# A change to a kernel

A Trainium2 kernel in Tile. Each change is traced through the code before it is run; then its result is given, and at the end why.

## The inputs

The reference program's inputs, by name, type and shape:

~~~text
x: float32 [8, 512, 256]
cond_1024: float32 [8, 256]
mask_BxS_bk1: bool [8, 512]
L0_cond_Wq: float32 [256, 256]
L0_cond_bq: float32 [256]
L0_cond_Wk: float32 [256, 256]
L0_cond_bk: float32 [256]
L0_cond_Wv: float32 [256, 256]
L0_cond_bv: float32 [256]
L0_cond_Wo: float32 [256, 256]
L0_cond_bo: float32 [256]
L0_cond_Wln1: float32 [256, 512]
L0_cond_bln1: float32 [512]
L0_cond_Wln2: float32 [256, 512]
L0_cond_bln2: float32 [512]
L0_cond_W1: float32 [256, 1024]
L0_cond_b1: float32 [1024]
L0_cond_W2: float32 [1024, 256]
L0_cond_b2: float32 [256]
L1_cond_W_mod: float32 [256, 1536]
L1_cond_b_mod: float32 [1536]
L1_cond_W_qkv: float32 [256, 3072]
L1_cond_W_out: float32 [1024, 256]
L1_cond_b_out: float32 [256]
L1_cond_W1: float32 [256, 1024]
L1_cond_b1: float32 [1024]
L1_cond_W2: float32 [1024, 256]
L1_cond_b2: float32 [256]
L2_cond_qkv_w: float32 [768, 256]
L2_cond_qkv_b: float32 [768]
L2_cond_proj_w: float32 [256, 256]
L2_cond_proj_b: float32 [256]
L2_cond_fc1_w: float32 [1024, 256]
L2_cond_fc1_b: float32 [1024]
L2_cond_fc2_w: float32 [256, 1024]
L2_cond_fc2_b: float32 [256]
L2_cond_ada_w: float32 [1536, 256]
L2_cond_ada_b: float32 [1536]
L3_cond_norm1_w: float32 [256]
L3_cond_norm1_b: float32 [256]
L3_cond_norm2_w: float32 [256]
L3_cond_norm2_b: float32 [256]
L3_cond_adaln1_W: float32 [256, 768]
L3_cond_adaln1_b: float32 [768]
L3_cond_adaln2_W: float32 [256, 768]
L3_cond_adaln2_b: float32 [768]
L3_cond_in_proj_W: float32 [256, 1024]
L3_cond_conv_w: float32 [512, 1, 4]
L3_cond_conv_b: float32 [512]
L3_cond_x_proj_W: float32 [512, 80]
L3_cond_dt_proj_W: float32 [16, 512]
L3_cond_dt_proj_b: float32 [512]
L3_cond_A_log: float32 [512, 32]
L3_cond_Dp: float32 [512]
L3_cond_out_proj_W: float32 [512, 256]
L3_cond_w1: float32 [256, 384]
L3_cond_w2: float32 [256, 384]
L3_cond_w3: float32 [384, 256]
~~~

## The kernel

This version passes the check below. Parts that the changes do not touch are left out, as marked.

~~~python
from contextlib import ExitStack
import concourse.bass as bass
import concourse.tile as tile
from concourse import mybir
from concourse._compat import with_exitstack
F32 = mybir.dt.float32
U8 = mybir.dt.uint8
AF = mybir.ActivationFunctionType
ALU = mybir.AluOpType
AX = mybir.AxisListType
PSUM = bass.MemoryType.PSUM
B, L, D = 8, 512, 256
N_STATE, D_IN, DT_RANK = 32, 512, 16
N_Q, N_G = D_IN // 32, N_STATE // 4
NEG = 1.0e9
C_ID, C_MEAN, C_EM, C_E32, C_E64 = 0, 128, 256, 384, 896
C_BASE, C_END = 256, 1408
# ... lines 18 to 24 left out
VEC = {}
for _n, _k in _VECS:
    VEC[_n] = (sum(k for _, k in VEC.values()), _k)
N_VEC = sum(k for _, k in _VECS)
class Cfg:
    def __init__(self, layer, hd, pad, n_groups, eps, gelu, mods):
        self.layer, self.hd, self.pad, self.n_groups = layer, hd, pad, n_groups
        self.hpc = 128 // pad
        self.nh = 4 * self.hpc
        self.qscale = float(hd) ** -0.5
        self.eps, self.gelu = eps, gelu
        self.sh1, self.sc1, self.g1, self.sh2, self.sc2, self.g2 = mods
# ... lines 37 to 41 left out
def run_interleaved(*gens):
    live = list(gens)
    while live:
        live = [g for g in live if next(g, "end") != "end"]
def paced(gen, n, first=0):
    yield from (None for _ in range(first))
    turns = 0.0
    for _ in gen:
# ... lines 50 to 54 left out
def dit_mamba_kernel(ctx: ExitStack, tc: tile.TileContext, t, out):
    nc = tc.nc
    cpool = ctx.enter_context(tc.tile_pool(name="cpool", bufs=1))
    base = cpool.tile([128, C_BASE], F32, tag="base", name="base")
    nc.sync.dma_start(base, t["cst"][:, 0:C_BASE])
    ident = base[:, C_ID : C_ID + 128]
    mean_w = base[:, C_MEAN : C_MEAN + 128]
    vec = cpool.tile([128, N_VEC], F32, tag="vec", name="vec")
    nc.sync.dma_start(vec, t["vec"])
    eps_t = {}
    for e in (1e-5, 1e-6):
        eps_t[e] = cpool.tile([128, 1], F32, tag=f"eps{e}", name="eps_t")
        nc.vector.memset(eps_t[e], e)
    def vcol(name, i):
        o, k = VEC[name]
# ... lines 70 to 76 stand in the diff
    cT = cpool.tile([128, 2, B], F32, tag="cT", name="cT")
    sT = cpool.tile([128, 2, B], F32, tag="sT", name="sT")
    sc3 = [cpool.tile([128, 2, B], F32, tag=f"sc3{i}", name="sc3") for i in range(2)]
    sh3 = [cpool.tile([128, 2, B], F32, tag=f"sh3{i}", name="sh3") for i in range(2)]
    def use_exp_ln():
        with tc.high_priority():
            tc.keep_in_program_order(nc.scalar.preload_act_table_set("natural_log_exp_and_others"))
    def layernorm(x, sc, sh, eps, hpool, tmp, ps, sq_tag="sq", fine=False):
        mu = ps()
        for k in range(2):
            nc.tensor.matmul(mu, mean_w, x[:, k, :], start=k == 0, stop=k == 1)
        if fine:
            yield None
        h = hpool.tile([128, 2, L], F32, tag="h", name="h")
        nc.vector.tensor_tensor(h, x, mu[:, None, :].to_broadcast([128, 2, L]), ALU.subtract)
        yield None
        sq = tmp.tile([128, 2, L], F32, tag=sq_tag, name="sq")
        nc.scalar.activation(sq, h, AF.Square)
        if fine:
            yield None
        var = ps()
        for k in range(2):
            nc.tensor.matmul(var, mean_w, sq[:, k, :], start=k == 0, stop=k == 1)
        yield None
        r = tmp.tile([128, L], F32, tag="rstd", name="rstd")
        nc.scalar.activation(r, var, AF.Ln, bias=eps_t[eps])
        nc.scalar.activation(r, r, AF.Exp, scale=-0.5)
        yield None
        nc.gpsimd.tensor_tensor(h, h, r[:, None, :].to_broadcast([128, 2, L]), ALU.mult)
        for k in range(2):
            nc.gpsimd.tensor_scalar(h[:, k, :], h[:, k, :], sc(k), sh(k), ALU.mult, ALU.add)
        yield h
    def col(tile_, c0, b):
        return lambda k: tile_[:, c0 + k, b : b + 1]
# ... lines 111 to 132 stand in the diff
                nc.scalar.dma_start(
                    w, t[f"wmod{l}"][:, c0 : c0 + half * 128].rearrange("(k p) m -> p k m", p=128)
                )
                for m in range(half):
                    o = (i * half + m) * B
                    for k in range(2):
                        nc.tensor.matmul(
                            mp[:, o : o + B], w[:, k, m * 128 : (m + 1) * 128], src[:, k, :],
                            start=k == 0, stop=k == 1,
                        )
            o = VEC[f"bmod{l}"][0]
            nc.vector.tensor_tensor(
                modT[l],
                mp[:, 0 : n * B].rearrange("p (m b) -> p m b", b=B),
                vec[:, o : o + n, None].to_broadcast([128, n, B]),
                ALU.add,
            )
            for c0 in (0, 4) if l == 0 else (2, 8):
# ... lines 151 to 226 stand in the diff
                for g in range(cfg.n_groups):
                    units.append(Unit(len(units), cfg, b, g))
# ... lines 229 to 387 stand in the diff
                        ss[j], u.qT[r, c, qt * 128 : (qt + 1) * 128], u.kT[r, c, :], start=True, stop=True
                    )
                for j in range(4):
                    i = 32 * j + 17
                    nc.vector.tensor_reduce(
# ... lines 393 to 465 stand in the diff
            y = apool.tile([128, L], F32, tag="y", name="y")
            nc.scalar.activation(y, p, AF.Identity, bias=vcol(bias, m))
# ... lines 468 to 522 stand in the diff
        mh = mctx.enter_context(tc.tile_pool(name="mh", bufs=1))
        scr = mctx.enter_context(tc.tile_pool(name="scr", bufs=2, space=bass.MemoryType.DRAM))
        ps_m = mctx.enter_context(tc.tile_pool(name="ps_m", bufs=1, space=PSUM))
        def bank():
            return ps_m.tile([128, L], F32, tag="bank", name="bank")
        def load(name, shape, tag):
            w = mp_.tile(shape, F32, tag=tag, name="w_" + tag)
            nc.sync.dma_start(w, t[name].rearrange("(k p) m -> p k m", p=128))
            return w
        w_in = load("w_in", [128, 2, 1024], "w_in")
        w_x = load("w_x", [128, 4, 80], "w_x")
# ... lines 534 to 562 left out
        st = {}
        def chunks(n, product, take):
            for c in range(n):
                p = product(c)
                yield
                take(c, p)
                yield
        def dense(w, src, n_k):
            def product(c):
                p = bank()
                for k in range(n_k):
                    nc.tensor.matmul(
                        p, w[:, k, c * 128 : (c + 1) * 128], src[:, k, :], start=k == 0, stop=k == n_k - 1
                    )
                return p
            return product
# ... lines 579 to 585 stand in the diff
                ):
                    yield
                xp = mp_.tile([128, 4, L + 6], F32, tag="xp", name="xp")
                st["xp"] = xp
                nc.gpsimd.memset(xp[:, :, 0:3], 0.0)
                nc.gpsimd.memset(xp[:, :, L + 3 : L + 6], 0.0)
                zs = m2.tile([128, 4, L], F32, tag="zs", name="zs")
                st["zs", b] = zs
                yield from chunks(
                    8, dense(w_in, h, 2),
# ... lines 596 to 626 left out
            def step(c):
                p = bank()
                nc.tensor.matmul(
                    p, w_dt[64:80, c * 128 : (c + 1) * 128], bcd[64:80, :], start=True, stop=True
                )
                return p
            p = step(0)
            yield
            for c in range(4):
# ... lines 636 to 655 left out
                for src, dst in ((dt, dt_s), (uc, ud_s)):
                    dst.append(scr.tile([128, L], F32, tag="du", name="du_s", bufs=16))
# ... lines 658 to 660 left out
        def post3(b, xs):
            x = st.pop(("x", b))
            def add(gate):
                def take(m, p):
                    nc.vector.scalar_tensor_tensor(
                        x[:, m, :], p, modT[3][:, gate + m, b : b + 1], x[:, m, :], ALU.mult, ALU.add
                    )
# ... lines 668 to 695 left out
        def recur(b, rev, ys):
            u, ud, dt_s, ud_s, bc_s = st.pop(("in", b, rev))
            def spread(q):
                rep = []
                for name, s in (("dtr", dt_s), ("ur", ud_s)):
                    rt = mp_.tile([128, L], F32, tag=name, name=name, bufs=2 if name == "ur" else 3)
                    src = s[q // 4][32 * (q % 4) : 32 * (q % 4) + 32, :]
# ... lines 703 to 708 left out
            src = bc_s.rearrange("(i g n) t -> i n g t", i=2, n=4)
# ... lines 710 to 725 left out
            def rows(q):
                return slice(32 * (q % 4), 32 * (q % 4) + 32)
# ... lines 728 to 747 left out
            def take(c):
                if rev:
                    nc.vector.tensor_tensor(ys[:, c, :], st["zs", b][:, c, :], yc[c], ALU.mult)
                else:
                    nc.scalar.copy(ys[:, c, :], yc[c])
            def sums(k):
# ... lines 754 to 762 left out
                for i in range(2):
                    nc.tensor.matmul(
                        yc[c][r, :], r32, h[:, i, :], start=False, stop=gp == n_p - 1 and i == 1,
                        tile_position=(0, r.start),
# ... lines 767 to 791 left out
        mctx.enter_context(
            tc.manual_schedule(
                engines={nc.tensor.engine, nc.vector.engine, nc.scalar.engine, nc.gpsimd.engine}
# ... lines 795 to 798 left out
        after = iter(())
# ... lines 800 to 814 left out
    def pad_heads(w, axis, hd=16, pad=32):
# ... lines 816 to 831 left out
    q2 = a["L2_cond_qkv_w"].T
# ... lines 833 to 870 left out
    vec = np.zeros((128, N_VEC), f)
# ... lines 872 to 902 left out
~~~

## The check

Each version is built for the chip and then run in the instruction-level simulator with its race detector on. The run must end, and the outputs must be finite and agree with the reference within bounds. A version can fail by a data race, a semaphore race, a deadlock, NaN or inf, wrong values, a read of memory that it has not written, or a refusal by the build. The simulator fills memory that was never written with NaN and refuses most reads of bytes that still belong to an earlier tile. Tile gives a tile its slot at its first write; tiles of one tag take their slots in the order in which the code first writes them, while other ready work may be reordered; a deadlock over slots is found when the kernel is built.

## Change 1, to the kernel above

~~~diff
--- before.py
+++ after.py
@@ -70,7 +70,9 @@
         assert i < k
         return vec[:, o + i : o + i + 1]
     dram = ctx.enter_context(tc.tile_pool(name="dram", bufs=1, space=bass.MemoryType.DRAM))
-    x_mid = [dram.tile([D, L], F32, tag=f"xm{b}", name="x_mid") for b in range(B)]
+    x_mid = {
+        (l, b): dram.tile([D, L], F32, tag=f"xm{l}_{b}", name="x_mid") for l in range(3) for b in range(B)
+    }
     modT = []
     for l, n in enumerate((8, 12, 12, 12)):
         modT.append(cpool.tile([128, n, B], F32, tag=f"mod{l}", name="modT"))
@@ -111,22 +113,19 @@
     with ExitStack() as actx:
         apool = actx.enter_context(tc.tile_pool(name="apool", bufs=1))
         a2 = actx.enter_context(tc.tile_pool(name="a2", bufs=2))
-        ps = actx.enter_context(tc.tile_pool(name="ps", bufs=8, space=PSUM))
-        def bank(name="bank"):
-            return ps.tile([128, L], F32, tag="s", name=name)
-        xb = [apool.tile([128, 2, L], F32, tag=f"x{b}", name="xt") for b in range(B)]
-        def load_x(b):
-            nc.sync.dma_start(
-                xb[b], t["xT"][:, b * L : (b + 1) * L].rearrange("(k p) n -> p k n", p=128)
-            )
+        ps = actx.enter_context(tc.tile_pool(name="ps", bufs=1, space=PSUM))
+        def score_bank():
+            return ps.tile([128, L], F32, tag="s", name="s", bufs=6)
+        def dense_bank():
+            return ps.tile([128, L], F32, tag="d", name="d")
         nc.sync.dma_start(cT, t["cT"].rearrange("(k p) n -> p k n", p=128))
         nc.scalar.activation(sT, cT, AF.Silu)
         use_exp_ln()
         def modulation(l):
             n = modT[l].shape[1]
-            mp = bank()
             src = cT if l == 0 else sT
             half = n // 2
+            mp = dense_bank()
             for i in range(2):
                 w = apool.tile([128, 2, half * 128], F32, tag="g", name="wmod")
                 c0 = i * half * 128
@@ -151,76 +150,107 @@
                 nc.vector.tensor_scalar(
                     modT[l][:, c0 : c0 + 2, :], modT[l][:, c0 : c0 + 2, :], 1.0, None, ALU.add
                 )
-        one17 = apool.tile([128, 1], F32, tag="one17", name="one17")
-        nc.vector.tensor_reduce(one17, ident.rearrange("p (j d) -> p d j", d=32)[:, 17, :], AX.X, ALU.add)
-        for l in (0, 2):
-            o, n = VEC[f"bk{l}"]
-            nc.vector.tensor_tensor(
-                vec[:, o : o + n], vec[:, o : o + n], one17.to_broadcast([128, n]), ALU.add
-            )
-        modulation(0)
-        load_x(0)
+        def late_modulations():
+            for l in range(1, 4):
+                modulation(l)
+            for i, (w, bias, s0, h0) in enumerate((("n1w", "n1b", 2, 0), ("n2w", "n2b", 8, 6))):
+                ow, ob = VEC[w][0], VEC[bias][0]
+                bw = vec[:, ow : ow + 2, None].to_broadcast([128, 2, B])
+                bb = vec[:, ob : ob + 2, None].to_broadcast([128, 2, B])
+                s = modT[3][:, s0 : s0 + 2, :]
+                nc.vector.tensor_tensor(sc3[i], s, bw, ALU.mult)
+                nc.vector.tensor_tensor(sh3[i], s, bb, ALU.mult)
+                nc.vector.tensor_tensor(sh3[i], sh3[i], modT[3][:, h0 : h0 + 2, :], ALU.add)
+        x_of = {}
+        def load_x(l, b):
+            x = apool.tile([128, 2, L], F32, tag="x", name="x", bufs=5)
+            src = x_mid[l - 1, b] if l else t["xT"][:, b * L : (b + 1) * L]
+            nc.sync.dma_start(x, src.rearrange("(k p) n -> p k n", p=128))
+            x_of[l, b] = x
         W = {}
+        def real(a):
+            return a.rearrange("p (h r) -> p h r", r=32)[:, :, 0:16]
         def load_attn(cfg, g=0):
             l = cfg.layer
-            n = 1536 if l == 1 else 1280
-            w = apool.tile([128, 2, n], F32, tag="wqkv", name="wqkv")
             src = t[f"wqkv{l}"].rearrange("(k p) m -> p k m", p=128)
-            for i in range(3):
-                o, m = i * 512, min(512, n - i * 512)
-                o_src = i * 1024 + g * 512 if l == 1 else o
-                nc.sync.dma_start(w[:, :, o : o + m], src[:, :, o_src : o_src + m])
-            W["qkv"] = w
-            if l != 1:
+            w = apool.tile([128, 2, 1536 if l == 1 else 768], F32, tag="wqkv", name="wqkv")
+            if l == 1:
+                for i in range(3):
+                    o = i * 1024 + g * 512
+                    nc.sync.dma_start(w[:, :, i * 512 : (i + 1) * 512], src[:, :, o : o + 512])
+            else:
+                for i in range(2):
+                    pad = a2.tile([128, 2, L], F32, tag="p", name="pad", bufs=4)
+                    nc.sync.dma_start(pad, src[:, :, i * 512 : (i + 1) * 512])
+                    for k in range(2):
+                        dst = w[:, k, i * 256 : (i + 1) * 256].rearrange("p (h r) -> p h r", r=16)
+                        nc.gpsimd.tensor_copy(dst, real(pad[:, k, :]))
+                nc.sync.dma_start(w[:, :, 512:768], src[:, :, 1024:1280])
                 bv = apool.tile([128, D], F32, tag="bv", name="bv")
                 nc.sync.dma_start(bv, t[f"bv{l}"].to_broadcast([128, D]))
                 W["bv"] = bv
+            W["qkv"] = w
         def load_out(cfg):
             l = cfg.layer
-            nco = 4 * cfg.n_groups
-            for name, shape, tag in (
-                (f"wo{l}", [128, nco, D], "wo"),
-                (f"w1{l}", [128, 2, 1024], "w1"),
-                (f"w2{l}", [128, 8, D], "w2"),
-            ):
+            wo = apool.tile([128, 8 if l == 1 else 2, D], F32, tag="wo", name="w_wo")
+            if l == 1:
+                nc.sync.dma_start(wo, t["wo1"].rearrange("(k p) m -> p k m", p=128))
+            else:
+                for k in range(2):
+                    for j in range(8):
+                        o = (8 * k + j) * 32
+                        nc.sync.dma_start(wo[16 * j : 16 * j + 16, k, :], t[f"wo{l}"][o : o + 16, :])
+            W["wo"] = wo
+            for name, shape, tag in ((f"w1{l}", [128, 2, 1024], "w1"), (f"w2{l}", [128, 8, D], "w2")):
                 w = apool.tile(shape, F32, tag=tag, name="w_" + tag)
                 nc.sync.dma_start(w, t[name].rearrange("(k p) m -> p k m", p=128))
                 W[tag] = w
+        load_x(0, 0)
         load_attn(CFGS[0])
-        acst = apool.tile([128, C_END - C_BASE], F32, tag="acst", name="acst")
-        nc.sync.dma_start(acst, t["cst"][:, C_BASE:C_END])
-        def cst(col0, i, n):
-            o = col0 - C_BASE + i
-            return acst[:, o : o + n]
-        for b in range(1, 3):
-            load_x(b)
+        modulation(0)
+        e64 = apool.tile([8, L], F32, tag="e64", name="e64")
+        nc.sync.dma_start(e64, t["cst"][0:8, C_E64:C_END])
+        e32 = a2.tile([128, 2, L], F32, tag="p", name="e32", bufs=4)
+        nc.sync.dma_start(e32[0:16, 0, :], t["cst"][0:16, C_E32:C_E64])
+        e16 = apool.tile([16, D], F32, tag="e16", name="e16")
+        nc.vector.tensor_copy(e16.rearrange("p (h r) -> p h r", r=16), real(e32[0:16, 0, :]))
+        load_x(0, 1)
         load_out(CFGS[0])
-        for b in range(3, B):
-            load_x(b)
-        for l in range(1, 4):
-            modulation(l)
-        for i, (w, bias, s0, h0) in enumerate((("n1w", "n1b", 2, 0), ("n2w", "n2b", 8, 6))):
-            ow, ob = VEC[w][0], VEC[bias][0]
-            bw = vec[:, ow : ow + 2, None].to_broadcast([128, 2, B])
-            bb = vec[:, ob : ob + 2, None].to_broadcast([128, 2, B])
-            s = modT[3][:, s0 : s0 + 2, :]
-            nc.vector.tensor_tensor(sc3[i], s, bw, ALU.mult)
-            nc.vector.tensor_tensor(sh3[i], s, bb, ALU.mult)
-            nc.vector.tensor_tensor(sh3[i], sh3[i], modT[3][:, h0 : h0 + 2, :], ALU.add)
+        pick = apool.tile([128, 64], F32, tag="pick", name="pick")
+        nc.vector.tensor_copy(pick.rearrange("p (h r) -> p h r", r=16), real(ident))
+        bqk = apool.tile([128, 4, 2], F32, tag="bqk", name="bqk")
+        bank0 = dense_bank()
+        for i, name in enumerate(("bq0", "bk0", "bq2", "bk2")):
+            o = VEC[name][0]
+            src = vec[:, o : o + 4].rearrange("p (k e) -> p e k", e=2)
+            for e in range(2):
+                nc.tensor.matmul(
+                    bank0[64 * e : 64 * e + 64, 2 * i : 2 * i + 2], pick, src[:, e, :], start=True, stop=True,
+                    tile_position=(0, 64 * e),
+                )
+        nc.vector.tensor_copy(bqk.rearrange("p i k -> p (i k)"), bank0[:, 0:8])
+        bqk_of = {0: (0, 1), 2: (2, 3)}
+        qts = [apool.tile([128, 4, L], F32, tag=f"qT{i}", name="qT") for i in range(2)]
+        kts = [apool.tile([128, 4, L], F32, tag=f"kT{i}", name="kT") for i in range(2)]
         vt = [apool.tile([128, 2048], F32, tag=f"vt{i}", name="vt") for i in range(2)]
+        one17 = apool.tile([128, 1], F32, tag="one17", name="one17")
+        nc.vector.tensor_reduce(one17, ident.rearrange("p (j d) -> p d j", d=32)[:, 17, :], AX.X, ALU.add)
+        def clear(i):
+            nc.gpsimd.memset(qts[i], 0.0)
+            nc.gpsimd.memset(kts[i], 0.0)
+            nc.gpsimd.tensor_scalar(kts[i], kts[i], one17, None, ALU.add)
+            nc.gpsimd.memset(vt[i], 0.0)
+            nc.gpsimd.memset(vt[i].rearrange("p (n d) -> p n d", d=32)[:, :, 16:17], 1.0)
         negp = [apool.tile([128, 4, 128], F32, tag=f"negp{i}", name="negp") for i in range(2)]
         for i in range(2):
+            clear(i)
             nc.gpsimd.memset(negp[i], 0.0)
-        def clear_v(v):
-            nc.gpsimd.memset(v, 0.0)
-            nc.gpsimd.memset(v.rearrange("p (n d) -> p n d", d=32)[:, :, 16:17], 1.0)
-        for i in range(2):
-            clear_v(vt[i])
         class Unit:
             def __init__(self, idx, cfg, b, g):
                 self.idx, self.cfg, self.b, self.g = idx, cfg, b, g
                 self.first = b == 0 and g == 0
                 self.last = b == B - 1 and g == cfg.n_groups - 1
+                self.ot = {}
         units = []
         for cfg in CFGS:
             for b in range(B):
@@ -229,159 +259,231 @@
         h_of = {}
         def rows(cfg, j):
             return slice(j * cfg.pad, (j + 1) * cfg.pad)
+        PASS, KEEP = "pass", "keep"
+        class Dense:
+            def __init__(self):
+                self.queues = [[], []]
+                self.turn, self.held, self.taking, self.fresh = 0, None, None, False
+            def take(self):
+                if self.taking:
+                    self.taking()
+                self.taking = None
+            def step(self, i):
+                q = self.queues[i]
+                while q:
+                    r = next(q[0], None)
+                    if r is None:
+                        q.pop(0)
+                        continue
+                    self.held = i if r is KEEP else None
+                    if r is PASS:
+                        return False
+                    if r is not KEEP:
+                        self.taking = r
+                    return True
+                return False
+            def product(self, own=None):
+                self.take()
+                if own and self.held is None:
+                    self.taking = own()
+                    return None
+                if self.held is not None:
+                    self.step(self.held)
+                else:
+                    first = self.turn
+                    self.turn = 1 - first
+                    if not self.step(first):
+                        self.step(1 - first)
+                return own
+            def finish(self, i):
+                while self.queues[i]:
+                    self.take()
+                    if self.held is not None:
+                        self.step(self.held)
+                    elif not self.step(i) and self.queues[i]:
+                        self.step(1 - i)
+                self.take()
+        dense = Dense()
+        def normed(x, sc, sh, eps):
+            mu = dense_bank()
+            for k in range(2):
+                nc.tensor.matmul(mu, mean_w, x[:, k, :], start=k == 0, stop=k == 1)
+            h = a2.tile([128, 2, L], F32, tag="h", name="h")
+            sq = apool.tile([128, 2, L], F32, tag="sq", name="sq")
+            def centre():
+                nc.vector.tensor_tensor(h, x, mu[:, None, :].to_broadcast([128, 2, L]), ALU.subtract)
+                nc.scalar.activation(sq, h, AF.Square)
+            yield centre
+            yield PASS
+            var = dense_bank()
+            for k in range(2):
+                nc.tensor.matmul(var, mean_w, sq[:, k, :], start=k == 0, stop=k == 1)
+            def scale():
+                r = apool.tile([128, L], F32, tag="rstd", name="rstd")
+                nc.scalar.activation(r, var, AF.Ln, bias=eps_t[eps])
+                nc.scalar.activation(r, r, AF.Exp, scale=-0.5)
+                nc.gpsimd.tensor_tensor(h, h, r[:, None, :].to_broadcast([128, 2, L]), ALU.mult)
+                for k in range(2):
+                    nc.gpsimd.tensor_scalar(h[:, k, :], h[:, k, :], sc(k), sh(k), ALU.mult, ALU.add)
+            yield scale
+            yield PASS
+            yield PASS
+            yield h
+        def plain(w, o, src, n):
+            p = dense_bank()
+            for k in range(n):
+                nc.tensor.matmul(p, w[:, k, o : o + 128], src[:, k, :], start=k == 0, stop=k == n - 1)
+            return p
         def prep(u):
             cfg, b, l = u.cfg, u.b, u.cfg.layer
+            if u.g == 0:
+                mod = modT[l]
+                for h in normed(x_of[l, b], col(mod, cfg.sc1, b), col(mod, cfg.sh1, b), cfg.eps):
+                    if callable(h) or h is PASS:
+                        yield h
+                h_of[b] = h
             if l == 1 or (u.first and l > 0):
                 load_attn(cfg, u.g)
-            if u.g == 0:
-                mod = modT[l]
-                for h in layernorm(xb[b], col(mod, cfg.sc1, b), col(mod, cfg.sh1, b), cfg.eps, a2, apool, bank):
-                    yield
-                h_of[b] = h
+            nxt = units[u.idx + 1] if u.idx + 1 < len(units) else None
+            if nxt and nxt.g == 0 and (nxt.cfg.layer, nxt.b) not in x_of:
+                load_x(nxt.cfg.layer, nxt.b)
             h = h_of[b]
             w = W["qkv"]
-            u.qT = a2.tile([128, 4, L], F32, tag="qT", name="qT")
-            u.kT = a2.tile([128, 4, L], F32, tag="kT", name="kT")
+            i2 = u.idx % 2
+            if l == 2 and b < 2:
+                clear(i2)
+            u.qT, u.kT = qts[i2], kts[i2]
+            u.v = vt[i2].rearrange("p (t h d) -> p t h d", t=4, d=cfg.pad)
+            if l == 1:
+                for c in range(4):
+                    p = plain(w, c * 128, h, 2)
+                    yield lambda: nc.vector.tensor_scalar(u.qT[:, c, :], p, cfg.qscale, None, ALU.mult)
+                    p = plain(w, 512 + c * 128, h, 2)
+                    yield lambda: nc.scalar.copy(u.kT[:, c, :], p)
+                for tt in range(4):
+                    p = dense_bank()
+                    for k in range(2):
+                        nc.tensor.matmul(
+                            p, h[:, k, tt * 128 : (tt + 1) * 128], w[:, k, 1024:1536], start=k == 0, stop=k == 1
+                        )
+                    yield lambda: nc.scalar.copy(u.v[:, tt, :, :], p.rearrange("p (h d) -> p h d", d=64))
+                return
             if l == 2:
-                m8 = a2.tile([128, L], U8, tag="m8", name="m8")
+                m8 = apool.tile([128, L], U8, tag="m8", name="m8")
                 nc.sync.dma_start(m8, t["mask"][:, b * L : (b + 1) * L].to_broadcast([128, L]))
                 mq = apool.tile([128, L], F32, tag="mq", name="mq")
                 nc.gpsimd.tensor_scalar(mq, m8, cfg.qscale, 0.0, ALU.mult, ALU.add)
-                mk = apool.tile([1, L], F32, tag="mk", name="mk")
-                nc.gpsimd.tensor_scalar(mk, m8[0:1, :], -1.0, NEG / cfg.qscale, ALU.add, ALU.mult)
-            for c in range(4):
-                pp = []
+                mk = apool.tile([4, L], F32, tag="mk", name="mk")
+                nc.gpsimd.tensor_scalar(mk, m8[0:4, :], -1.0, NEG / cfg.qscale, ALU.add, ALU.mult)
+                for c in range(4):
+                    nc.sync.dma_start(u.qT[16:128:32, c, :], mq[0:4, :])
+                    nc.sync.dma_start(u.kT[16:128:32, c, :], mk)
+            iq, ik = bqk_of[l]
+            def place(dst, k, src):
+                for e in range(2):
+                    for j in range(4):
+                        o = 64 * e + 16 * j
+                        nc.sync.dma_start(dst[32 * j : 32 * j + 16, 2 * k + e, :], src[o : o + 16, :])
+            for k in range(2):
+                p = plain(w, k * 128, h, 2)
+                def queries():
+                    qs = a2.tile([128, L], F32, tag="qks", name="qs", bufs=2)
+                    if l == 0:
+                        nc.vector.tensor_scalar(qs, p, bqk[:, iq, k : k + 1], cfg.qscale, ALU.add, ALU.mult)
+                    else:
+                        nc.vector.scalar_tensor_tensor(qs, p, bqk[:, iq, k : k + 1], mq, ALU.add, ALU.mult)
+                    place(u.qT, k, qs)
+                yield queries
+                p = plain(w, 256 + k * 128, h, 2)
+                def keys():
+                    ks = a2.tile([128, L], F32, tag="qks", name="ks", bufs=2)
+                    nc.scalar.activation(ks, p, AF.Identity, bias=bqk[:, ik, k : k + 1])
+                    place(u.kT, k, ks)
+                yield keys
+            for half in range(2):
+                p = dense_bank()
                 for i in range(2):
-                    p = bank()
-                    pp.append(p)
-                    o = i * 512 + c * 128
-                    masked = l == 2 and i == 1
-                    for k in range(2):
-                        nc.tensor.matmul(
-                            p, w[:, k, o : o + 128], h[:, k, :],
-                            start=k == 0, stop=k == 1 and not masked,
-                        )
-                    if masked:
-                        nc.tensor.matmul(p, cst(C_EM, 0, 128)[0:1, :], mk, start=False, stop=True)
-                pq, pk = pp
-                if l == 0:
-                    nc.vector.tensor_scalar(
-                        u.qT[:, c, :], pq, vcol("bq0", c), cfg.qscale, ALU.add, ALU.mult
-                    )
-                elif l == 1:
-                    nc.vector.tensor_scalar(u.qT[:, c, :], pq, cfg.qscale, None, ALU.mult)
-                else:
-                    nc.vector.scalar_tensor_tensor(
-                        u.qT[:, c, :], pq, vcol("bq2", c), mq, ALU.add, ALU.mult
-                    )
-                if l == 1:
-                    nc.scalar.copy(u.kT[:, c, :], pk)
-                else:
-                    nc.scalar.activation(u.kT[:, c, :], pk, AF.Identity, bias=vcol(f"bk{l}", c))
-                yield
-            v = vt[u.idx % 2]
-            if l == 2 and b < 2:
-                clear_v(v)
-            u.v = v.rearrange("p (t h d) -> p t h d", t=4, d=cfg.pad)
-            nv = 512 if l == 1 else 256
-            for half in range(2):
-                for i in range(2):
-                    p = bank()
                     tt = half * 2 + i
                     for k in range(2):
                         nc.tensor.matmul(
-                            p[:, 0:nv], h[:, k, tt * 128 : (tt + 1) * 128], w[:, k, 1024 : 1024 + nv],
+                            p[:, i * 256 : (i + 1) * 256], h[:, k, tt * 128 : (tt + 1) * 128], w[:, k, 512:768],
                             start=k == 0, stop=k == 1,
                         )
-                    pv = p[:, 0:nv].rearrange("p (h d) -> p h d", d=cfg.hd)
-                    if l == 1:
-                        nc.scalar.copy(u.v[:, tt, :, :], pv)
-                    else:
-                        nc.vector.tensor_tensor(
-                            u.v[:, tt, :, 0 : cfg.hd], pv,
-                            W["bv"].rearrange("p (h d) -> p h d", d=cfg.hd), ALU.add,
-                        )
-                yield
-        ot_of = {}
+                yield lambda: nc.vector.tensor_tensor(
+                    u.v[:, 2 * half : 2 * half + 2, :, 0:16],
+                    p.rearrange("p (t h d) -> p t h d", t=2, d=16),
+                    W["bv"].rearrange("p (h d) -> p h d", d=16)[:, None, :, :].to_broadcast([128, 2, 16, 16]),
+                    ALU.add,
+                )
+        def out_tile():
+            return a2.tile([128, L], F32, tag="ot", name="ot", bufs=12)
         def attend_q(u):
             cfg, nh = u.cfg, u.cfg.nh
-            ot = a2.tile([128, 4, L], F32, tag="ot", name="ot", bufs=3)
-            ot_of[u.b, u.g] = ot
             negm = a2.tile([128, 4, nh], F32, tag="negm", name="negm")
-            sums = a2.tile([128, 4, nh], F32, tag="sums", name="sums")
-            turn, weigh = [], []
-            def transposes(pr):
-                pt = a2.tile([128, 2, L], F32, tag="p", name="pt", bufs=4)
-                for jj in range(2):
-                    tp = bank("tp")
+            u.sums = a2.tile([128, 4, nh], F32, tag="sums", name="sums", bufs=4)
+            pr, pt, o = {}, {}, {}
+            def scores(it):
+                c, qt = divmod(it, 4)
+                ss = [score_bank() for _ in range(2)]
+                for j in range(2):
+                    r = rows(cfg, j)
+                    nc.tensor.matmul(
+                        ss[j], u.qT[r, c, qt * 128 : (qt + 1) * 128], u.kT[r, c, :], start=True, stop=True
+                    )
+                return ss
+            def weights(it, ss):
+                c, qt = divmod(it, 4)
+                pr[it] = a2.tile([128, 2, L], F32, tag="p", name="pr", bufs=4)
+                for j in range(2):
+                    h = 2 * c + j
+                    nm = negm[:, qt, h : h + 1]
+                    nc.vector.tensor_reduce(nm, ss[j], AX.X, ALU.max, negate=True)
+                    nc.scalar.activation(
+                        pr[it][:, j, :], ss[j], AF.Exp, bias=nm, accum_out=u.sums[:, qt, h : h + 1]
+                    )
+            def turned(it):
+                pt[it] = a2.tile([128, 2, L], F32, tag="p", name="pt", bufs=4)
+                p = pr.pop(it)
+                for j in range(2):
+                    tp = score_bank()
                     for kt in range(4):
                         sl = slice(kt * 128, (kt + 1) * 128)
-                        nc.tensor.transpose(tp[:, sl], pr[:, jj, sl], ident)
-                    nc.vector.tensor_copy(pt[:, jj, :], tp)
-                return pt
-            def weighted(c, j0, qt, o, pt):
+                        nc.tensor.transpose(tp[:, sl], p[:, j, sl], ident)
+                    nc.vector.tensor_copy(pt[it][:, j, :], tp)
+            def weigh(it):
+                c, qt = divmod(it, 4)
+                if qt == 0:
+                    o[c] = ps.tile([128, L], F32, tag="o", name="o")
+                p = pt.pop(it)
                 for kt in range(4):
-                    for jj in range(2):
+                    for j in range(2):
                         nc.tensor.matmul(
-                            o[rows(cfg, j0 + jj), qt * 128 : (qt + 1) * 128],
-                            u.v[:, kt, c * cfg.hpc + j0 + jj, :],
-                            pt[:, jj, kt * 128 : (kt + 1) * 128],
-                            start=kt == 0, stop=kt == 3,
+                            o[c][rows(cfg, j), qt * 128 : (qt + 1) * 128], u.v[:, kt, c * 2 + j, :],
+                            p[:, j, kt * 128 : (kt + 1) * 128], start=kt == 0, stop=kt == 3,
                         )
-                if qt == 3 and j0 + 2 == cfg.hpc:
-                    nc.scalar.copy(ot[:, c, :], o)
-            def advance(n_turn, n_weigh):
-                while len(turn) > n_turn:
-                    *at, pr = turn.pop(0)
-                    weigh.append((*at, transposes(pr)))
-                while len(weigh) > n_weigh:
-                    weighted(*weigh.pop(0))
-            for c in range(4):
-                o = bank("o")
-                for j0 in range(0, cfg.hpc, 2):
-                    h0 = c * cfg.hpc + j0
-                    for qt in range(4):
-                        ss = [bank("s") for _ in range(2)]
-                        for jj in range(2):
-                            r = rows(cfg, j0 + jj)
-                            nc.tensor.matmul(
-                                ss[jj], u.qT[r, c, qt * 128 : (qt + 1) * 128], u.kT[r, c, :],
-                                start=True, stop=True,
-                            )
-                        pr = a2.tile([128, 2, L], F32, tag="p", name="pr", bufs=4)
-                        for jj in range(2):
-                            h = h0 + jj
-                            nm = negm[:, qt, h : h + 1]
-                            nc.vector.tensor_reduce(nm, ss[jj], AX.X, ALU.max, negate=True)
-                            nc.scalar.activation(
-                                pr[:, jj, :], ss[jj], AF.Exp, bias=nm, accum_out=sums[:, qt, h : h + 1]
-                            )
-                        advance(0, 1)
-                        turn.append((c, j0, qt, o, pr))
-                        yield
-            advance(0, 0)
-            rec = a2.tile([128, 4, nh], F32, tag="rec", name="rec")
-            nc.vector.reciprocal(rec, sums)
-            p = bank()
-            for qt in range(4):
-                nc.tensor.matmul(
-                    p[0:nh, qt * 128 : (qt + 1) * 128], rec[:, qt, :], ident, start=True, stop=True
-                )
-            recT = apool.tile([nh, L], F32, tag="y", name="recT")
-            nc.vector.tensor_copy(recT, p[0:nh, :])
-            yield
-            for c in range(4):
-                p = bank()
-                nc.tensor.matmul(p, cst(C_E64, c * 128, 128)[0:nh, :], recT, start=True, stop=True)
-                nc.vector.tensor_tensor(ot[:, c, :], ot[:, c, :], p, ALU.mult)
-                yield
+                if qt == 3:
+                    u.ot[c] = out_tile()
+                    nc.scalar.copy(u.ot[c], o[c])
+            for it in range(18):
+                if it < 16:
+                    ss = scores(it)
+                    dense.take()
+                    weights(it, ss)
+                    dense.product()
+                    dense.take()
+                if 0 <= it - 1 < 16:
+                    turned(it - 1)
+                if it >= 2:
+                    weigh(it - 2)
+                if it < 17:
+                    dense.product()
         def attend_k(u):
             cfg = u.cfg
-            ot = a2.tile([128, 4, L], F32, tag="ot", name="ot", bufs=3)
-            ot_of[u.b, u.g] = ot
-            q2 = {}
-            def largest(c, qt):
-                ss = [bank("s") for _ in range(4)]
+            q2, o = {}, {}
+            u.s16 = a2.tile([16, L], F32, tag="s16", name="s16")
+            def largest(n):
+                c, qt = divmod(n, 4)
+                ss = [score_bank() for _ in range(4)]
                 for j in range(4):
                     r = rows(cfg, j)
                     nc.tensor.matmul(
@@ -393,73 +495,67 @@
                         negp[c % 2][:, qt, i : i + 1], ss[j], AX.X, ALU.max, negate=True
                     )
             def extend(c):
-                p = bank()
+                p = dense_bank()
                 for qt in range(4):
                     nc.tensor.transpose(p[:, qt * 128 : (qt + 1) * 128], negp[c % 2][:, qt, :], ident)
                 q2[c] = a2.tile([128, L], F32, tag="q2", name="q2")
-                nc.vector.tensor_tensor(q2[c], u.qT[:, c, :], p, ALU.add)
-            def scores(c, kt):
-                ss = [bank("st") for _ in range(4)]
+                return lambda: nc.vector.tensor_tensor(q2[c], u.qT[:, c, :], p, ALU.add)
+            def weigh(c, kt, pt):
+                if kt == 0:
+                    o[c] = ps.tile([128, L], F32, tag="o", name="o")
+                for j in range(4):
+                    nc.tensor.matmul(
+                        o[c][rows(cfg, j), :], u.v[:, kt, c * 4 + j, :], pt[j // 2][:, j % 2, :],
+                        start=kt == 0, stop=kt == 3
+                    )
+                if kt < 3:
+                    return
+                ot = out_tile()
+                nc.scalar.copy(ot, o[c])
+                if c % 2 == 0:
+                    u.ot[c // 2] = out_tile()
+                for j in range(4):
+                    d = 64 * (c % 2) + 16 * j
+                    nc.sync.dma_start(u.ot[c // 2][d : d + 16, :], ot[32 * j : 32 * j + 16, :])
+                nc.sync.dma_start(u.s16[4 * c : 4 * c + 4, :], ot[16:128:32, :])
+            for n in range(5):
+                largest(n)
+                dense.product()
+                dense.fresh = False
+            own = dense.product(lambda: extend(0))
+            while own:
+                own = dense.product(own)
+            dense.take()
+            late = None
+            for n in range(16):
+                c, i = divmod(n, 4)
+                ss = [score_bank() for _ in range(4)]
                 for j in range(4):
                     r = rows(cfg, j)
                     nc.tensor.matmul(
-                        ss[j], u.kT[r, c, kt * 128 : (kt + 1) * 128], q2[c][r, :], start=True, stop=True
+                        ss[j], u.kT[r, c, i * 128 : (i + 1) * 128], q2[c][r, :], start=True, stop=True
                     )
+                dense.take()
                 pt = [a2.tile([128, 2, L], F32, tag="p", name="pt", bufs=4) for _ in range(2)]
-                for j in range(4):
+                for j in range(3):
                     nc.scalar.activation(pt[j // 2][:, j % 2, :], ss[j], AF.Exp)
-                return pt
-            def weigh(c, kt, o, pt):
-                for j in range(4):
-                    nc.tensor.matmul(
-                        o[rows(cfg, j), :], u.v[:, kt, c * 4 + j, :], pt[j // 2][:, j % 2, :],
-                        start=kt == 0, stop=kt == 3
-                    )
-                if kt == 3:
-                    nc.scalar.copy(ot[:, c, :], o)
-            def divide(c):
-                p = bank()
-                for qt in range(4):
-                    sl = slice(qt * 128, (qt + 1) * 128)
-                    nc.tensor.transpose(p[:, sl], ot[:, c, sl], ident)
-                rec = a2.tile([128, 16], F32, tag="rec", name="rec")
-                nc.vector.reciprocal(rec, p.rearrange("p (n d) -> p n d", d=32)[:, :, 16])
-                yield
-                wide = a2.tile([128, 16, 32], F32, tag="wide", name="wide")
-                nc.gpsimd.tensor_copy(wide, rec[:, :, None].to_broadcast([128, 16, 32]))
-                p = bank()
-                for qt in range(4):
-                    nc.tensor.transpose(
-                        p[:, qt * 128 : (qt + 1) * 128], wide[:, 4 * qt : 4 * qt + 4, :], ident
-                    )
-                nc.vector.tensor_tensor(ot[:, c, :], ot[:, c, :], p, ALU.mult)
-                yield
-            for qt in range(4):
-                largest(0, qt)
-                yield
-            extend(0)
-            late, dividing = None, iter(())
-            for c in range(4):
-                o = bank("o")
-                for i in range(4):
-                    pt = scores(c, i)
-                    if c < 3:
-                        largest(c + 1, i)
-                    if late:
-                        weigh(*late)
-                    late = c, i, o, pt
-                    next(dividing, None)
-                    yield
-                if c < 3:
-                    extend(c + 1)
-                weigh(*late)
-                late = None
-                dividing = divide(c)
-            yield from dividing
-        def attend(u):
-            return attend_q(u) if u.cfg.layer == 1 else attend_k(u)
+                if i == 3 and c < 3:
+                    own = lambda c=c: extend(c + 1)
+                own = dense.product(own)
+                if own:
+                    while own:
+                        own = dense.product(own)
+                dense.take()
+                nc.scalar.activation(pt[1][:, 1, :], ss[3], AF.Exp)
+                if n + 5 < 16:
+                    largest(n + 5)
+                if late:
+                    weigh(*late)
+                late = c, i, pt
+                dense.product()
+            weigh(*late)
         def residual(cfg, b, m, p, bias, gate):
-            x = xb[b]
+            x = x_of[cfg.layer, b]
             if gate is None:
                 nc.vector.scalar_tensor_tensor(x[:, m, :], p, vcol(bias, m), x[:, m, :], ALU.add, ALU.add)
                 return
@@ -468,55 +564,93 @@
             nc.vector.scalar_tensor_tensor(
                 x[:, m, :], y, modT[cfg.layer][:, gate + m, b : b + 1], x[:, m, :], ALU.mult, ALU.add
             )
-        def post(u):
+        def long_product(w, m, srcs, per):
+            p = dense_bank()
+            n = len(srcs)
+            for c in range(n):
+                nc.tensor.matmul(
+                    p, w[:, c, m * 128 : (m + 1) * 128], srcs[c], start=c == 0, stop=c == n - 1
+                )
+                if c % per == per - 1 and c < n - 1:
+                    yield KEEP
+            yield p
+        def post(pair):
+            u = pair[-1]
             cfg, b, l = u.cfg, u.b, u.cfg.layer
             wo, w1, w2 = W["wo"], W["w1"], W["w2"]
-            nco = 4 * cfg.n_groups
+            if l == 1:
+                for v in pair:
+                    rec = a2.tile([128, 4, 8], F32, tag="rec", name="rec")
+                    nc.vector.reciprocal(rec, v.sums)
+                    p = dense_bank()
+                    for qt in range(4):
+                        nc.tensor.matmul(
+                            p[0:8, qt * 128 : (qt + 1) * 128], rec[:, qt, :], ident, start=True, stop=True
+                        )
+                    rt = apool.tile([16, L], F32, tag="recT", name="recT")
+                    yield lambda: nc.vector.tensor_copy(rt[0:8, :], p[0:8, :])
+                    for c in range(4):
+                        p = dense_bank()
+                        nc.tensor.matmul(p, e64[:, c * 128 : (c + 1) * 128], rt[0:8, :], start=True, stop=True)
+                        yield lambda: nc.vector.tensor_tensor(v.ot[c], v.ot[c], p, ALU.mult)
+            else:
+                rt = apool.tile([16, L], F32, tag="recT", name="recT")
+                nc.vector.reciprocal(rt, u.s16)
+                for k in range(2):
+                    p = dense_bank()
+                    nc.tensor.matmul(p, e16[:, k * 128 : (k + 1) * 128], rt, start=True, stop=True)
+                    yield lambda: nc.vector.tensor_tensor(u.ot[k], u.ot[k], p, ALU.mult)
+            srcs = [v.ot[c] for v in pair for c in sorted(v.ot)]
             for m in range(2):
-                p = bank()
-                for c in range(nco):
-                    nc.tensor.matmul(
-                        p, wo[:, c, m * 128 : (m + 1) * 128], ot_of[b, c // 4][:, c % 4, :],
-                        start=c == 0, stop=c == nco - 1,
-                    )
-                residual(cfg, b, m, p, f"bo{l}", cfg.g1)
-            yield
+                for p in long_product(wo, m, srcs, 2):
+                    if p is KEEP:
+                        yield p
+                yield lambda: residual(cfg, b, m, p, f"bo{l}", cfg.g1)
             mod = modT[l]
-            for h in layernorm(xb[b], col(mod, cfg.sc2, b), col(mod, cfg.sh2, b), cfg.eps, a2, apool, bank):
-                yield
-            p2 = [bank("p2") for _ in range(2)]
-            for half in range(2):
-                g = apool.tile([128, 4, L], F32, tag="g", name="g")
-                for i in range(4):
-                    c = half * 4 + i
-                    p = bank()
-                    for k in range(2):
-                        nc.tensor.matmul(
-                            p, w1[:, k, c * 128 : (c + 1) * 128], h[:, k, :], start=k == 0, stop=k == 1
-                        )
-                    nc.scalar.activation(g[:, i, :], p, cfg.gelu, bias=vcol(f"b1{l}", c))
-                use_exp_ln()
-                yield
-                for m in range(2):
-                    for c in range(4):
-                        nc.tensor.matmul(
-                            p2[m], w2[:, half * 4 + c, m * 128 : (m + 1) * 128], g[:, c, :],
-                            start=half == 0 and c == 0, stop=half == 1 and c == 3,
-                        )
-                yield
+            yield PASS
+            for h in normed(x_of[l, b], col(mod, cfg.sc2, b), col(mod, cfg.sh2, b), cfg.eps):
+                if callable(h) or h is PASS:
+                    yield h
+            g = apool.tile([128, 8, L], F32, tag="g", name="g")
+            for c in range(8):
+                p = plain(w1, c * 128, h, 2)
+                if c % 2:
+                    yield lambda: nc.scalar.activation(g[:, c, :], p, AF.Identity, bias=vcol(f"b1{l}", c))
+                else:
+                    yield lambda: nc.vector.tensor_scalar(g[:, c, :], p, vcol(f"b1{l}", c), None, ALU.add)
+            while not dense.fresh:
+                yield PASS
+            nc.scalar.activation(g, g, cfg.gelu)
+            use_exp_ln()
+            yield PASS
+            yield PASS
             for m in range(2):
-                residual(cfg, b, m, p2[m], f"b2{l}", cfg.g2)
-            if l == 2:
-                nc.sync.dma_start(x_mid[b].rearrange("(k p) n -> p k n", p=128), xb[b])
+                for p in long_product(w2, m, [g[:, c, :] for c in range(8)], 2):
+                    if p is KEEP:
+                        yield p
+                yield lambda: residual(cfg, b, m, p, f"b2{l}", cfg.g2)
+            nc.sync.dma_start(x_mid[l, b].rearrange("(k p) n -> p k n", p=128), x_of.pop((l, b)))
             if u.last and l < 2:
                 load_out(CFGS[l + 1])
-        run_interleaved(prep(units[0]))
-        done = iter(())
-        for i, u in enumerate(units):
-            ahead = prep(units[i + 1]) if i + 1 < len(units) else iter(())
-            run_interleaved(done, attend(u), ahead)
-            done = post(u) if u.g == u.cfg.n_groups - 1 else iter(())
-        run_interleaved(done)
+        with tc.manual_schedule(
+            engines={nc.tensor.engine, nc.vector.engine, nc.scalar.engine, nc.gpsimd.engine}
+        ):
+            dense.queues[1].append(prep(units[0]))
+            dense.finish(1)
+            late_modulations()
+            pair = []
+            for i, u in enumerate(units):
+                if i + 1 < len(units):
+                    dense.queues[1].append(prep(units[i + 1]))
+                dense.fresh, dense.turn = True, 1
+                (attend_q if u.cfg.layer == 1 else attend_k)(u)
+                dense.finish(1)
+                pair.append(u)
+                if u.g == u.cfg.n_groups - 1:
+                    dense.queues[0].append(post(pair))
+                    pair = []
+            dense.fresh = True
+            dense.finish(0)
     with ExitStack() as mctx:
         mp_ = mctx.enter_context(tc.tile_pool(name="mp", bufs=1))
         m2 = mctx.enter_context(tc.tile_pool(name="m2", bufs=2))
@@ -579,7 +713,7 @@
         def prep3(b, rev):
             if not rev:
                 x = mp_.tile([128, 2, L], F32, tag="x", name="x", bufs=2)
-                nc.sync.dma_start(x, x_mid[b].rearrange("(k p) n -> p k n", p=128))
+                nc.sync.dma_start(x, x_mid[2, b].rearrange("(k p) n -> p k n", p=128))
                 st["x", b] = x
                 for h in layernorm(
                     x, col(sc3[0], 0, b), col(sh3[0], 0, b), 1e-5, mh, mh, bank, "g3", fine=True
~~~

### Trace

1. Hunks in order.
 - `x_mid` becomes 24 DRAM tiles keyed by (layer, batch).
 - Pool `ps` gets tags "s" (6 banks), "d" (1) and "o" (1). `xb`, eight resident tiles, becomes tag "x" with 5 slots, filled by `load_x`.
 - Weights of layers 0 and 2 are packed to 16 columns per head. `e64`, `e16`, `pick`, `bqk`, fixed `qts`/`kts`, `one17` and `clear` are added.
 - Class `Dense` holds two generator queues and the flags `turn`, `held`, `taking`, `fresh`.
 - `normed`, `prep`, `attend_q`, `attend_k` and `post` are rewritten around it. Tag "ot" has 12 slots; `s16` and `h` have 2; `g` has 1.
 - The driver loop runs under `tc.manual_schedule` for tensor, vector, scalar and gpsimd.
 - `prep3` reads `x_mid[2, b]`.

2. PSUM count: 6 + 1 + 1 = 8 tiles of [128, 512] fp32, each 2 KiB per partition. The Trainium skill's PSUM page gives 8 banks of 2 KiB, so the pool fits exactly. The earlier modulation use of "d" is read out by its `tensor_tensor` before the next `dense_bank()` is written.

3. Can two "d" products be open with the first one's reader emitted later? `product` begins with `self.take()`, which emits the pending reader before any generator is stepped. `finish` also calls `self.take()` at the top of each trip. A KEEP sets `held`, and the next call steps only that queue, so a half-built long product keeps the bank alone. The single bank is safe.

4. Late-binding closures: `yield lambda: ... p` reads `p` and `c` when called. The call comes in `take()` before the generator resumes, so the values are still the current ones. `lambda c=c: extend(c + 1)` binds its own c, and `extend` returns a reader for its local p. This closes.

5. `bqk`: `pick` keeps the columns of `ident` that are real, giving 64 columns. The matmul output occupies partitions 64e to 64e+63 with `tile_position=(0, 64 * e)`, matching its start partition. K is 128 and N is 2. Both e halves lie in different quadrants, so a start flag in one half clears nothing in the other.

6. `post` contains a wait in Python: `while not dense.fresh: yield PASS`. When is `fresh` true while queue 0 is stepped? The driver sets `dense.fresh, dense.turn = True, 1` and calls `attend_k`. Its first loop is `largest(n)`, `dense.product()`, `dense.fresh = False`, the last line inside the loop. Exactly one `product` call per layer-0 unit therefore sees `fresh` true.

7. That one call, run for unit 1. `taking` is None after `finish(1)`, and `held` is None. `first = self.turn` is 1 and `turn` becomes 0. `step(1)` resumes `prep(units[2])`, appended just before. With `u.g == 0` it enters `normed`, writes `mu`, and yields `centre`, which is callable. `step` sets `taking` and returns True, so `if not self.step(first)` does not step queue 0. Then `fresh` becomes False.

8. The rest of unit 1: product 2 has turn 0 and starts `post` of unit 0. It goes through the two divisions, two output products, `normed` and eight w1 products, if enough turns remain, and then sits at `yield PASS`. `finish(1)` may step queue 0, but it never sets `fresh`. `post` of unit 1 is appended behind it, and `step` works only on `q[0]`.

9. Unit 2: `fresh` True, `turn` 1. Product 1 steps `prep(units[3])`, which again yields `centre`. Queue 0 is untouched and `fresh` goes False. Units 3 to 7 repeat this, because each has a next unit whose prep begins with `normed` (unit 7 prepares the first layer-1 unit, also g == 0). Could `held` divert product 1 to queue 0? A PASS sets `held` to None, so no. The gelu, the w2 products and the `x_mid[0, 0]` store of batch 0 are not emitted anywhere in layer 0. Only `attend_q`, which never clears `fresh`, lets them go on.

10. Consequence for tag "x", 5 slots. `load_x(0, 0)` and `load_x(0, 1)` come first. `prep(1)` loads x2, `prep(2)` x3, `prep(3)` x4: five tiles. `prep(4)`, run during unit 3, loads x5, the sixth. Its slot must come from an earlier x. The tile x0 is still read and written by `residual(cfg, b, m, p, f"b2{l}", cfg.g2)` and by the store in `post` of unit 0, emitted later. The tiles x1 to x4 also wait for posts queued behind it. None is released.

11. The cycle: `prep(5)`, in unit 4, issues `nc.tensor.matmul(mu, mean_w, x[:, k, :], ...)` on x5. Under `manual_schedule` the tensor instructions keep code order, as the name and its engine set indicate. The matmul waits for the x5 load, the load waits for x0's slot, and x0's slot waits for w2 matmuls that stand later in the same tensor order. No line breaks this.

12. Tag "s16" has 2 slots and meets the same blockage. Unit 0's tile is released by the reciprocal in its `post`, but those of units 1 and 2 are not, since their posts never start in layer 0. Unit 3's DMA into `u.s16` cannot get a slot before those posts. The `u.ot` tiles of units 1 and on are held as well.

13. A second effect: `prep(7)` traces `load_x(1, 0)`, reading `x_mid[0, 0]`, before the store that fills it has been traced. In code order that is a read of unwritten DRAM. Whether the builder would refuse it while tracing is not decided by the printed lines; in execution, the slot cycle at x5 stands before it.

14. Remaining places: score matmuls in two or four row tiles write separate "s" banks. `recT` is sized [16, L] in both branches. The `x_mid` keys match in `prep3`. None of these comes before step 11.

15. Weighing: the stall of `post` is fixed by Python control flow and does not depend on timing. It leaves all five x slots held when the sixth is needed, with the releasing work behind the waiting matmul. The forecast is a deadlock over slots, found at the build; the unwritten `x_mid` read ranks second.

Verdict before the run: it deadlocks (chance of passing: 6 in 100).

### Result

The version deadlocked.

~~~text
DeadlockException: Deadlock detected!
Tile x_2437 (needed by I-2438, InstDMACopy from kernel.py::168) is waiting for a slot of tag 'x' (without tag= or offset=, a tile's tag is its name) of pool 'apool' (bufs=5); all of that tag's slots are held by x_114, x_1228, x_158, x_1812, x_497.
Tile wqkv_4937 (needed by I-4938, InstDMACopy from kernel.py::180) is waiting for a slot of tag 'wqkv' (without tag= or offset=, a tile's tag is its name) of pool 'apool' (bufs=1); all of that tag's slots are held by wqkv_116.
Tile w_wo_11105 (needed by I-11106, InstDMACopy from kernel.py::197) is waiting for a slot of tag 'wo' of pool 'apool' (bufs=1); all of that tag's slots are held by w_wo_160.
Tile w_w1_11107 (needed by I-11108, InstDMACopy from kernel.py::206) is waiting for a slot of tag 'w1' of pool 'apool' (bufs=1); all of that tag's slots are held by w_w1_177.
Tile w_w2_11109 (needed by I-11110, InstDMACopy from kernel.py::206) is waiting for a slot of tag 'w2' of pool 'apool' (bufs=1); all of that tag's slots are held by w_w2_179.
Tile bv_15104 (needed by I-15105, InstDMACopy from kernel.py::190) is waiting for a slot of tag 'bv' (without tag= or offset=, a tile's tag is its name) of pool 'apool' (bufs=1); all of that tag's slots are held by bv_126.
Tile m8_15875 (needed by I-15876, InstDMACopy from kernel.py::373) is waiting for a slot of tag 'm8' (without tag= or offset=, a tile's tag is its name) of pool 'apool' (bufs=1); all of that tag's slots are held by m8_15113.
Tile s16_2340 (needed by I-2651, InstDMACopy from kernel.py::520) is waiting for a slot of tag 's16' (without tag= or offset=, a tile's tag is its name) of pool 'a2' (bufs=2); all of that tag's slots are held by s16_1025, s16_1715.
If the tiles on a line above must be live at the same time, raise bufs= for their tag or give some of them another tag.
  line 1032, in kernel: with tile.TileContext(nc) as tc:
~~~

## Trying a fix

Steps 6 to 10 hold: `x_2437` is the sixth "x" tile, x5, with all five slots held; step 12 covers `s16_2340`. `dense.fresh = False` inside the first loop of `attend_k` set this off. The repair must keep `fresh` true until queue 0 has had its turn.

~~~diff
--- before.py
+++ after.py
@@ -522,5 +522,5 @@
                 largest(n)
                 dense.product()
-                dense.fresh = False
+            dense.fresh = False
             own = dense.product(lambda: extend(0))
             while own:
~~~

Now the second product, with `turn` 0, resumes the waiting `post` while `fresh` is true, before the unit's score exponentials. Counted turns let `post` end two units later in layer 0 and three in layer 2, just in time for five x slots and two s16 slots. New risks are a miscounted turn, a hidden slot cycle over `sq`, `h` or `p`, and wrong values in the repacked layers. The count favours a pass. Chance of passing: 80 in 100.

The patched version passed the check.

The run confirms that moving `dense.fresh = False` behind the first loop cures the fault; no other line changed, and it was not run on a chip. The packed weights, the five x slots and the overlap stay. Later products of that loop may now start the gelu as well. The turn counts are not proven by the run. By them "just in time" fits layer 2 only: in layer 0, `post` of unit 0 ends in unit 2, while x5 is first loaded in unit 3.

## Why change 1 failed

A slot is freed only by its tile's last use, so a use held back by a Python flag must be emitted before the engine order reaches work that needs the slot. Both orders come from the printed code. Before the change, `run_interleaved` advanced every live generator each round, `post` waited on no flag, and `xb` held all eight batches.

On a chip. The build stops while the instructions are being ordered, so no program exists and nothing reaches a chip.

The trace in hindsight. The forecast was right. Steps 7 and 9 decided it: the single fresh product always goes to `prep`. Step 10's count agrees with the five holders named, and step 12's with s16_1025 and s16_1715.

Step 1 lists `one17` as added, though the diff only moves it; nothing rests on that. Step 11 guessed from the name that `manual_schedule` keeps code order; the deadlock fits that.

The result settles step 13's doubt: the build got as far as slot ordering, so tracing did not refuse the early `x_mid[0, 0]` read. The patched version does not have that second fault: `post` of unit 0 can go on in unit 2, before `prep(7)` loads `x_mid[0, 0]` in unit 6.

To carry over. When a change makes generators wait on a Python flag, run by hand which queue is stepped while the flag is true. Then count the pool slots held by work that the flag holds back against the loads traced meanwhile.
